# A change to a kernel

A Trainium2 kernel in Tile for eight cores. Each change is traced through the code before it is run; then its result is given, and at the end why.

## The reference

~~~python
import numpy as np
import jax
import jax.numpy as jnp
def _softmax(x, axis=-1):
    return jax.nn.softmax(x, axis=axis)
def _gelu(x):
    return jax.nn.gelu(x, approximate=True)
def _silu(x):
    return jax.nn.silu(x)
def _sigmoid(x):
    return jax.nn.sigmoid(x)
def _layernorm(x, axis=-1, eps=1e-05):
    m = jnp.mean(x, axis=axis, keepdims=True)
    v = jnp.var(x, axis=axis, keepdims=True)
    return (x - m) / jnp.sqrt(v + eps)
def _scatter_add(tgt, idx, src, axis=0):
    return tgt.at[idx].add(src)
def _segment_sum(src, seg, n):
    return jax.ops.segment_sum(src, seg, n)
kernel_name = 'mk_hybrid_d1_jaxref_r4_43a904'
def setup_float32(seed: int=0):
    np.random.seed(seed)
    _w = jnp.asarray
    def _L0_attn_a_setup():
        import jax, jax.numpy as jnp
        import numpy as np
        HIDDEN = 512
        NUM_HEADS = 16
        HEAD_DIM = HIDDEN // NUM_HEADS
        key = jax.random.key(0)
        ks = jax.random.split(key, 5)
        B, S, H = (2, 512, HIDDEN)
        qkv_bound = float(np.sqrt(6.0 / (H + 3 * H)))
        out_bound = float(np.sqrt(6.0 / (H + H)))
        return {'x': jax.random.normal(ks[0], (B, S, H), dtype=jnp.float32), 'W_qkv': jax.random.uniform(ks[1], (3 * H, H), minval=-qkv_bound, maxval=qkv_bound, dtype=jnp.float32), 'b_qkv': jnp.zeros((3 * H,), dtype=jnp.float32), 'W_out': jax.random.uniform(ks[2], (H, H), minval=-out_bound, maxval=out_bound, dtype=jnp.float32), 'b_out': jnp.zeros((H,), dtype=jnp.float32)}
    _L0_attn_a_in = _L0_attn_a_setup()
    def _L0_attn_b_setup():
        import jax, jax.numpy as jnp
        import numpy as np
        B, T, C = (4, 512, 512)
        NUM_HEADS = 16
        HEAD_SIZE = C // NUM_HEADS
        key = jax.random.key(0)
        ks = jax.random.split(key, 5)
        scale = 0.02
        return {'x': jax.random.normal(ks[0], (B, T, C), dtype=jnp.float32), 'w_qkv': jax.random.normal(ks[1], (C, 3 * NUM_HEADS * HEAD_SIZE), dtype=jnp.float32) * scale, 'b_qkv': jax.random.normal(ks[2], (3 * NUM_HEADS * HEAD_SIZE,), dtype=jnp.float32) * scale, 'w_proj': jax.random.normal(ks[3], (NUM_HEADS * HEAD_SIZE, C), dtype=jnp.float32) * scale, 'b_proj': jax.random.normal(ks[4], (C,), dtype=jnp.float32) * scale}
    _L0_attn_b_in = _L0_attn_b_setup()
    def _L0_ffn_setup():
        import jax, jax.numpy as jnp
        import numpy as np
        DIM_IN = 512
        DIM_HIDDEN = 2048
        key = jax.random.key(0)
        k_x, k_g, k_u, k_d = jax.random.split(key, 4)
        s_in = 1.0 / np.sqrt(DIM_IN)
        s_hid = 1.0 / np.sqrt(DIM_HIDDEN)
        x = jax.random.normal(k_x, (4, 512, DIM_IN), dtype=jnp.float32)
        w_gate = jax.random.uniform(k_g, (DIM_HIDDEN, DIM_IN), jnp.float32, -s_in, s_in)
        w_up = jax.random.uniform(k_u, (DIM_HIDDEN, DIM_IN), jnp.float32, -s_in, s_in)
        w_down = jax.random.uniform(k_d, (DIM_IN, DIM_HIDDEN), jnp.float32, -s_hid, s_hid)
        return {'x': x, 'w_gate': w_gate, 'w_up': w_up, 'w_down': w_down}
    _L0_ffn_in = _L0_ffn_setup()
    _d = {'L0_attn_a_x': _L0_attn_a_in['x'], 'L0_attn_a_W_qkv': _L0_attn_a_in['W_qkv'], 'L0_attn_a_b_qkv': _L0_attn_a_in['b_qkv'], 'L0_attn_a_W_out': _L0_attn_a_in['W_out'], 'L0_attn_a_b_out': _L0_attn_a_in['b_out'], 'L0_attn_b_w_qkv': _L0_attn_b_in['w_qkv'], 'L0_attn_b_b_qkv': _L0_attn_b_in['b_qkv'], 'L0_attn_b_w_proj': _L0_attn_b_in['w_proj'], 'L0_attn_b_b_proj': _L0_attn_b_in['b_proj'], 'L0_ffn_w_gate': _L0_ffn_in['w_gate'], 'L0_ffn_w_up': _L0_ffn_in['w_up'], 'L0_ffn_w_down': _L0_ffn_in['w_down']}
    _x0 = _d['L0_attn_a_x']
    _d['L0_attn_a_x'] = jax.random.normal(jax.random.fold_in(jax.random.key(0), 1), (2, 1024, 512), dtype=_x0.dtype)
    del _x0
    return _d
def reference_float32(L0_attn_a_x, L0_attn_a_W_qkv, L0_attn_a_b_qkv, L0_attn_a_W_out, L0_attn_a_b_out, L0_attn_b_w_qkv, L0_attn_b_b_qkv, L0_attn_b_w_proj, L0_attn_b_b_proj, L0_ffn_w_gate, L0_ffn_w_up, L0_ffn_w_down):
    def _L0_attn_a_ref(x, W_qkv, b_qkv, W_out, b_out):
        import jax, jax.numpy as jnp
        import numpy as np
        HIDDEN = 512
        NUM_HEADS = 16
        HEAD_DIM = HIDDEN // NUM_HEADS
        B, S, H = x.shape
        qkv = x @ W_qkv.T + b_qkv
        q, k, v = jnp.split(qkv, 3, axis=-1)
        def to_heads(t):
            return t.reshape(B, S, NUM_HEADS, HEAD_DIM).transpose(0, 2, 1, 3)
        q, k, v = (to_heads(q), to_heads(k), to_heads(v))
        scale = HEAD_DIM ** (-0.5)
        scores = jnp.einsum('bnqd,bnkd->bnqk', q, k) * scale
        causal = jnp.triu(jnp.ones((S, S), dtype=bool), k=1)
        scores = jnp.where(causal, -jnp.inf, scores)
        attn = jax.nn.softmax(scores, axis=-1)
        out = jnp.einsum('bnqk,bnkd->bnqd', attn, v)
        out = out.transpose(0, 2, 1, 3).reshape(B, S, H)
        return out @ W_out.T + b_out
    def _L0_attn_b_ref(x, w_qkv, b_qkv, w_proj, b_proj):
        import jax, jax.numpy as jnp
        import numpy as np
        B, T, C = (4, 512, 512)
        NUM_HEADS = 16
        HEAD_SIZE = C // NUM_HEADS
        b, t, c = x.shape
        h, d = (NUM_HEADS, HEAD_SIZE)
        qkv = x @ w_qkv + b_qkv
        q, k, v = jnp.split(qkv, 3, axis=-1)
        q = q.reshape(b, t, h, d).transpose(0, 2, 1, 3)
        k = k.reshape(b, t, h, d).transpose(0, 2, 1, 3)
        v = v.reshape(b, t, h, d).transpose(0, 2, 1, 3)
        scores = jnp.einsum('bhqd,bhkd->bhqk', q, k) * d ** (-0.5)
        causal = jnp.tril(jnp.ones((t, t), dtype=bool))
        scores = jnp.where(causal, scores, jnp.float32(-jnp.inf))
        attn = jax.nn.softmax(scores, axis=-1)
        out = jnp.einsum('bhqk,bhkd->bhqd', attn, v)
        out = out.transpose(0, 2, 1, 3).reshape(b, t, h * d)
        return out @ w_proj + b_proj
    def _L0_ffn_ref(x, w_gate, w_up, w_down):
        import jax, jax.numpy as jnp
        import numpy as np
        DIM_IN = 512
        DIM_HIDDEN = 2048
        gate = jnp.einsum('bsd,hd->bsh', x, w_gate)
        up = jnp.einsum('bsd,hd->bsh', x, w_up)
        gated = jax.nn.silu(gate) * up
        return jnp.einsum('bsh,dh->bsd', gated, w_down)
    x = L0_attn_a_x
    x = x + _L0_attn_a_ref(_layernorm(x, axis=-1), L0_attn_a_W_qkv, L0_attn_a_b_qkv, L0_attn_a_W_out, L0_attn_a_b_out)
    x = x + _L0_ffn_ref(_layernorm(x, axis=-1), L0_ffn_w_gate, L0_ffn_w_up, L0_ffn_w_down)
    x = x + _L0_attn_b_ref(_layernorm(x, axis=-1), L0_attn_b_w_qkv, L0_attn_b_b_qkv, L0_attn_b_w_proj, L0_attn_b_b_proj)
    x = x + _L0_ffn_ref(_layernorm(x, axis=-1), L0_ffn_w_gate, L0_ffn_w_up, L0_ffn_w_down)
    return x
_drawn_inputs = setup_float32
def setup_float32(seed=0):
    import zlib
    import numpy as np
    out = dict(_drawn_inputs(seed))
    spreads = {'L0_attn_a_b_qkv': (0.0, 0.1), 'L0_attn_a_b_out': (0.0, 0.1)}
    factors = {'L0_attn_b_b_qkv': 6.516, 'L0_attn_b_b_proj': 2.991}
    for name, (base, spread) in spreads.items():
        noise = np.random.default_rng([zlib.crc32(name.encode()), seed]).standard_normal(out[name].shape)
        drawn = base * np.exp(spread * noise) if base else spread * noise
        out[name] = jnp.asarray(drawn.astype(out[name].dtype))
    for name, factor in factors.items():
        out[name] = (out[name] * factor).astype(out[name].dtype)
    return out
def setup_inputs():
    return {k: jnp.asarray(v).astype(jnp.bfloat16) for k, v in setup_float32(0).items()}
def reference(**inputs):
    out = reference_float32(**{k: v.astype(jnp.float32) for k, v in inputs.items()})
    return jax.tree.map(lambda v: v.astype(jnp.bfloat16), out)
~~~

## The kernel

This version passes the check below.

~~~python
from concourse import mybir
import concourse.bass as bass
F32 = mybir.dt.float32
BF = mybir.dt.bfloat16
I16 = mybir.dt.int16
AF = mybir.ActivationFunctionType
ALU = mybir.AluOpType
GROUPS = [list(range(8))]
SCALE = 32 ** -0.5
def input_shard_spec():
    return {"L0_attn_a_x": ("core_a", None, None)}
def kernel(tc, ins, outs):
    nc = tc.nc
    out = outs[0]
    x = ins["L0_attn_a_x"]
    PS = bass.MemoryType.PSUM
    pid = nc.partition_id()
    seq = pid // 4
    chunk = pid % 4
    import contextlib
    es = contextlib.ExitStack()
    with es:
        con = es.enter_context(tc.tile_pool(name="con", bufs=1))
        dram = es.enter_context(tc.tile_pool(name="dram", bufs=1, space=bass.MemoryType.DRAM))
        wk = es.enter_context(tc.tile_pool(name="wk", bufs=3))
        mmp = es.enter_context(tc.tile_pool(name="mmp", bufs=3, space=PS))
        sp = es.enter_context(tc.tile_pool(name="sp", bufs=2, space=PS))
        op_ = es.enter_context(tc.tile_pool(name="op", bufs=2, space=PS))
        yp = es.enter_context(tc.tile_pool(name="yp", bufs=1, space=PS))
        ident = con.tile([128, 128], BF, name="ident")
        nc.gpsimd.memset(ident[:], 0.0)
        nc.gpsimd.affine_select(out=ident[:], in_=ident[:], pattern=[[-1, 128]], base=0, channel_multiplier=1,
                                compare_op=ALU.not_equal, fill=1.0)
        half = con.tile([128, 1], F32, name="half")
        nc.gpsimd.memset(half[:], -0.5)
        wide = con.tile([128, 4, 32], F32, name="wide")
        nc.gpsimd.memset(wide[:], -1.0)
        nc.gpsimd.affine_select(out=wide[:], in_=wide[:], pattern=[[32, 4], [1, 32]], base=0, channel_multiplier=-1,
                                compare_op=ALU.is_ge, fill=0.0)
        QB = [con.tile([128, 4, 4, 128], BF, name=f"qb{t}") for t in range(2)]
        NPD = 3
        PD = [[con.tile([128, 4, 128], BF, name=f"pd{n}{b}") for b in range(4)] for n in range(NPD)]
        nc.gpsimd.memset(QB[0][:], 0.0)
        for n in range(NPD):
            for b in range(1, 4):
                nc.gpsimd.memset(PD[n][b][:, :, 0:32 * b], 0.0)
        xs = [con.tile([128, 4, 512], BF, name=f"xs{h}") for h in range(2)]
        for n in range(4):
            nc.sync.dma_start(out=xs[0][:, n, :], in_=x[0, 128 * n:128 * n + 128, :])
        ba, bb = ins["L0_attn_a_b_qkv"], ins["L0_attn_b_b_qkv"]
        def bias_pp(src, n, name, eng):
            t = con.tile([128, n], BF, name=name + "b")
            eng.dma_start(out=t[:], in_=src.rearrange("(g p) -> p g", p=128))
            return t, con.tile([128, n], F32, name=name)
        def bias_bc(src, name, eng):
            t = con.tile([128, 512], BF, name=name)
            eng.dma_start(out=t[:], in_=src.rearrange("(o n) -> o n", o=1).broadcast_to([128, 512]))
            return t
        bqk_, bv, bo, wout = {}, {}, {}, {}
        bqk_["a"] = bias_pp(ba[0:1024], 8, "bqka", nc.scalar)
        bv["a"] = bias_bc(ba[1024:1536], "bva", nc.scalar)
        wqa = [con.tile([128, 4, 512], BF, name=f"wqa{i}") for i in range(3)]
        W = ins["L0_attn_a_W_qkv"]
        xob = con.tile([128, 2, 512], BF, name="xob")
        xv = x[0].rearrange("(t b c r) d -> c b r t d", t=2, b=4, c=4)
        nc.sync.dma_start_transpose(out=wqa[1][:], in_=W[512:1024, :])
        nc.sync.dma_start_transpose(out=wqa[0][:], in_=W[0:512, :])
        nc.sync.dma_start(out=xs[1][:], in_=x[0, 512:1024, :].rearrange("(n p) d -> p n d", p=128))
        nc.sync.dma_start_transpose(out=wqa[2][:], in_=W[1024:1536, :])
        for b in range(4):
            nc.scalar.dma_start(out=xob[32 * b:32 * b + 32, :, :], in_=xv[bass.ds(chunk, 1), b].rearrange("c r t d -> (c r) t d"))
        wout["a"] = con.tile([128, 4, 512], BF, name="wouta")
        wout["b"] = con.tile([128, 4, 512], BF, name="woutb")
        nc.sync.dma_start_transpose(out=wout["a"][:], in_=ins["L0_attn_a_W_out"][:, :])
        bo["a"] = bias_bc(ins["L0_attn_a_b_out"][:], "boa", nc.sync)
        bqk_["b"] = bias_pp(bb[0:1024], 8, "bqkb", nc.sync)
        bv["b"] = bias_bc(bb[1024:1536], "bvb", nc.sync)
        bo["b"] = bias_bc(ins["L0_attn_b_b_proj"][:], "bob", nc.sync)
        bqk = {l: v[1] for l, v in bqk_.items()}
        wg = con.tile([128, 4, 2048], BF, name="wg")
        wu = con.tile([128, 4, 2048], BF, name="wu")
        wd = con.tile([128, 16, 512], BF, name="wd")
        nc.sync.dma_start_transpose(out=wg[:], in_=ins["L0_ffn_w_gate"][:, :])
        nc.sync.dma_start_transpose(out=wu[:], in_=ins["L0_ffn_w_up"][:, :])
        nc.sync.dma_start_transpose(out=wd[:], in_=ins["L0_ffn_w_down"][:, :])
        wqb = con.tile([128, 4, 1536], BF, name="wqb")
        nc.sync.dma_start(out=wqb[:], in_=ins["L0_attn_b_w_qkv"].rearrange("(k p) n -> p k n", p=128))
        nc.sync.dma_start(out=wout["b"][:], in_=ins["L0_attn_b_w_proj"].rearrange("(k p) n -> p k n", p=128))
        now = [8000.0]
        def run(gen):
            for _ in gen:
                pass
        def sched(gens):
            ready = [0.0] * len(gens)
            conds = [None] * len(gens)
            live = list(range(len(gens)))
            while live:
                can = [i for i in live if conds[i] is None or conds[i]()]
                go = [i for i in can if ready[i] <= now[0]]
                if not go:
                    now[0] = min(ready[i] for i in can)
                    continue
                i = go[0]
                conds[i] = None
                step = next(gens[i], None)
                if step is None:
                    live.remove(i)
                elif callable(step):
                    conds[i] = step
                elif isinstance(step, tuple):
                    now[0] += step[0]
                    ready[i] = now[0] + step[1]
                else:
                    ready[i] = step
        events = {}
        def when(*names):
            yield lambda: all(n in events for n in names)
            yield max(events[n] for n in names)
        def fire(name, delay=0):
            events[name] = now[0] + delay
            return
            yield
        def layernorm(src, xT, box=None):
            st = wk.tile([128, 6], F32, name="st")
            mv = wk.tile([128, 2], F32, name="mv")
            ve = wk.tile([128, 1], F32, name="ve")
            rs = wk.tile([128, 1], F32, name="rs")
            xn = wk.tile([128, 512], BF, name="xnl", bufs=2)
            nc.vector.bn_stats(st[:], src)
            nc.vector.bn_aggr(mv[:], st[:])
            nc.vector.tensor_scalar(ve[:], mv[:, 1:2], 1e-5, None, op0=ALU.add)
            pw = nc.gpsimd.tensor_tensor(rs[:], ve[:], half[:], op=ALU.pow)
            if box is not None:
                box.append(pw)
            yield 0, 1600
            nc.vector.tensor_scalar(xn[:], src, mv[:, 0:1], rs[:], op0=ALU.subtract, op1=ALU.mult)
            yield 0, 600
            transpose4(xn[:], xT[:], nc.vector)
            yield 264, 600
        def after(cc, ins):
            for sig in cc.barrier_signals:
                tc.add_manual_dep(sig, ins.ins.name, mybir.DependencyInfo(
                    mybir.DependencyClass.NoSync, mybir.DependencyReason.DATA), reason="signal order")
        def transpose4(src, dst, eng):
            pt = mmp.tile([128, 4, 128], BF, name="pt", tag="mm")
            for k in range(4):
                nc.tensor.transpose(pt[:, k, :], src[:, 128 * k:128 * k + 128], ident[:])
            if eng is nc.scalar:
                nc.scalar.copy(dst, pt[:])
            else:
                nc.vector.tensor_copy(dst, pt[:])
        pdn = [0]
        def make_q(l, t, wq, xnT):
            ps = mmp.tile([128, 4, 128], F32, name="psq", tag="mm")
            for g in range(4):
                for k in range(4):
                    nc.tensor.matmul(ps[:, g, :], lhsT=wq(k, g), rhs=xnT(k), start=k == 0, stop=k == 3)
                yield 264, 0
            q = wk.tile([128, 4, 128], BF, name="q", bufs=2)
            nc.vector.tensor_tensor(q[:], ps[:], bqk[l][:, 0:4].unsqueeze(2).to_broadcast([128, 4, 128]), op=ALU.add)
            for j in range(4):
                sl = slice(32 * j, 32 * j + 32)
                nc.vector.tensor_copy(QB[t][sl, :, j, :], q[sl, :, :])
        def nosync(inst, earlier, why):
            tc.add_manual_dep(inst.ins, earlier.ins.name, mybir.DependencyInfo(
                mybir.DependencyClass.NoSync, mybir.DependencyReason.DATA), reason=why)
        def attention(l, t, KT, V, kbs, O, part=None, keep=None):
            units = [(g, kb) for g in range(4) for kb in kbs]
            obs, Ps = {}, {}
            opener = [None]
            def scores(u):
                g, kb = u
                b = kb - 4 * t
                s = sp.tile([128, 4, 128], F32, name="s")
                if b < 0:
                    P = wk.tile([128, 4, 128], BF, name="pf", bufs=5)
                    nc.tensor.matmul(s[:], lhsT=KT(g, kb), rhs=QB[t][:, g, :, :], start=True, stop=True)
                    nc.scalar.activation(P[:], s[:], AF.Exp, scale=SCALE)
                else:
                    if b == 0:
                        pdn[0] += 1
                    P = PD[pdn[0] % NPD][b]
                    nc.tensor.matmul(s[:, :, 32 * b:], lhsT=KT(g, kb), rhs=QB[t][:, g, :, 32 * b:], start=True, stop=True)
                    nc.scalar.activation(P[:, :, 32 * b:], s[:, :, 32 * b:], AF.Exp, scale=SCALE)
                    pm = P[:, :, 32 * b:32 * b + 32]
                    nc.vector.tensor_tensor(pm.bitcast(I16), pm.bitcast(I16), mask[:], op=ALU.bitwise_and)
                Ps[u] = P
                return 512 - 128 * max(b, 0)
            def values(u):
                g, kb = u
                gp = g // 2
                if g % 2 == 0 and kb == kbs[0]:
                    obs[gp] = op_.tile([128, 8, 33], F32, name="ob", tag="acc")
                ob, P = obs[gp], Ps.pop(u)
                for j in range(4):
                    h = 4 * g + j
                    first = h % 8 == 0 and kb == kbs[0]
                    mm = nc.tensor.matmul(ob[:, h % 8, :], lhsT=P[:, j, :], rhs=V(kb, h), start=first,
                                          stop=h % 8 == 7 and kb == kbs[-1], skip_group_check=True)
                    if first:
                        opener[0] = mm
                    elif kb == kbs[0]:
                        nosync(mm, opener[0], "bank opener")
                if g % 2 == 0 or kb != kbs[-1]:
                    return
                if keep is not None:
                    nc.vector.tensor_copy(keep[gp][:], ob[:])
                    return
                acc = ob
                if part is not None:
                    acc = part[gp]
                    nc.vector.tensor_tensor(acc[:], acc[:], ob[:], op=ALU.add)
                rc = wk.tile([128, 8], F32, name="rc")
                nc.vector.reciprocal(rc[:], acc[:, :, 32])
                nc.vector.tensor_tensor(O[:, 8 * gp:8 * gp + 8, :], acc[:, :, 0:32],
                                        rc[:].unsqueeze(2).to_broadcast([128, 8, 32]), op=ALU.mult)
            LAG = 2
            for i in range(len(units) + LAG):
                pe = act = 0
                if i < len(units):
                    n = scores(units[i])
                    pe, act = n / 1.95, (n + 61) / 1.2
                else:
                    act = 400
                if i >= LAG:
                    values(units[i - LAG])
                    pe += 100
                yield pe, max(act, 330) - pe
        def proj(l, O, res, dst):
            oT = wk.tile([128, 4, 128], BF, name="oT", bufs=2)
            yield 0, 600
            transpose4(O[:].rearrange("p h d -> p (h d)"), oT[:], nc.vector)
            yield 264, 600
            ps = mmp.tile([128, 512], F32, name="psy", tag="mm")
            for k in range(4):
                nc.tensor.matmul(ps[:], lhsT=oT[:, k, :], rhs=wout[l][:, k, :], start=k == 0, stop=k == 3)
            nc.vector.tensor_tensor(dst, ps[:], res, op=ALU.add)
            yield 1050, 800
        def ffn(xT, x1, dst, lag=2, start=0, dstart=0, before=None, name=None):
            y = None
            pend = []
            yield start
            def down():
                nonlocal y
                p, hh = pend.pop(0)
                if p == 0:
                    y = yp.tile([128, 512], F32, name="y")
                for i in range(2):
                    nc.tensor.matmul(y[:], lhsT=hh[:, i, :], rhs=wd[:, 2 * p + i, :], start=p + i == 0, stop=p == 7 and i == 1)
            for p in range(8):
                gu = mmp.tile([128, 4, 128], F32, name="gu", tag="mm")
                for w, wt in enumerate((wg, wu)):
                    for i in range(2):
                        for k in range(4):
                            nc.tensor.matmul(gu[:, 2 * w + i, :], lhsT=wt[:, k, 256 * p + 128 * i:256 * p + 128 * i + 128],
                                             rhs=xT[:, k, :], start=k == 0, stop=k == 3)
                        if (w, i) != (1, 1):
                            yield 264, 0
                th = wk.tile([128, 2, 128], F32, name="th")
                nc.scalar.activation(th[:], gu[:, 0:2, :], AF.Tanh, scale=0.5)
                sg = wk.tile([128, 2, 128], F32, name="sg")
                nc.vector.scalar_tensor_tensor(sg[:], th[:], 1.0, gu[:, 0:2, :], op0=ALU.add, op1=ALU.mult)
                hh = wk.tile([128, 2, 128], BF, name="hh", bufs=8)
                nc.vector.tensor_tensor(hh[:], sg[:], gu[:, 2:4, :], op=ALU.mult)
                yield 264, 0
                pend.append((p, hh))
                if len(pend) > lag:
                    if pend[0][0] == 0:
                        yield dstart
                        if before is not None:
                            yield from when(before)
                    down()
                    yield 525, 0
            while pend:
                if len(pend) == 1:
                    yield 0, 700
                down()
                yield 525, 0
            nc.vector.scalar_tensor_tensor(dst, y[:], 0.5, x1, op0=ALU.mult, op1=ALU.add)
            if name is not None:
                yield from fire(name)
            yield 0, 800
        def newT(n):
            return con.tile([128, 4, 128], BF, name=f"xT{n}")
        xnT = [con.tile([128, 4, 512], BF, name=f"xnT{h}") for h in range(2)]
        KTa = [con.tile([128, 4, 512], BF, name=f"kta{h}") for h in range(2)]
        Va = [con.tile([128, 4, 528], BF, name=f"va{t}") for t in range(2)]
        for t in range(2):
            nc.gpsimd.memset(Va[t][:].rearrange("p n (h d) -> p n h d", d=33)[:, :, :, 32:33], 1.0)
        nc.gpsimd.memset(QB[1][:], 0.0)
        X = [con.tile([128, 512], F32, name=f"xres{t}") for t in range(2)]
        RB = [con.tile([128, 512], F32, name=f"rb{t}") for t in range(2)]
        def prep_r(t):
            nc.gpsimd.tensor_tensor(RB[t][:], xob[:, t, :], bo["a"][:], op=ALU.add)
        def stats_a(t):
            ve = wk.tile([128, 4], F32, name="ve4", bufs=2)
            mv = [wk.tile([128, 2], F32, name="mv4", bufs=8) for n in range(4)]
            rs = wk.tile([128, 4], F32, name="rs4", bufs=2)
            for n in range(4):
                st = wk.tile([128, 6], F32, name="st")
                nc.vector.bn_stats(st[:], xs[t][:, n, :])
                nc.vector.bn_aggr(mv[n][:], st[:])
                nc.vector.tensor_scalar(ve[:, n:n + 1], mv[n][:, 1:2], 1e-5, None, op0=ALU.add)
                if n % 2:
                    nc.gpsimd.tensor_tensor(rs[:, n - 1:n + 1], ve[:, n - 1:n + 1], half[:].to_broadcast([128, 2]), op=ALU.pow)
            return mv, rs
        def norm_a(t, n, mv, rs):
            xn = wk.tile([128, 512], BF, name="xn", bufs=5)
            nc.vector.tensor_scalar(xn[:], xs[t][:, n, :], mv[n][:, 0:1], rs[:, n:n + 1], op0=ALU.subtract, op1=ALU.mult)
            return xn
        def tr_a(t, n, xn):
            transpose4(xn[:], xnT[t][:, :, 128 * n:128 * n + 128], nc.scalar)
        def xo_a(t):
            xo = wk.tile([128, 4, 128], BF, name="xo", bufs=2)
            for k in range(4):
                nc.vector.tensor_copy(xo[:, k, :].rearrange("p (b r) -> p b r", b=4),
                                      xnT[t][:, k, :].rearrange("p (b c r) -> p b c r", b=4, c=4)[:, :, bass.ds(chunk, 1), :].rearrange("p b c r -> p b (c r)"))
            return xo
        def k_a(t, eng):
            for g in range(4):
                ps = mmp.tile([128, 512], F32, name="psk", tag="mm")
                for k in range(4):
                    nc.tensor.matmul(ps[:], lhsT=wqa[1][:, k, 128 * g:128 * g + 128], rhs=xnT[t][:, k, :], start=k == 0, stop=k == 3)
                    if k == 1:
                        yield 525, 0
                if eng is nc.scalar:
                    nc.scalar.activation(KTa[t][:, g, :], ps[:], AF.Identity, bias=bqk["a"][:, 4 + g:5 + g])
                else:
                    nc.vector.tensor_scalar(KTa[t][:, g, :], ps[:], bqk["a"][:, 4 + g:5 + g], None, op0=ALU.add)
                yield 525, 0
        def v_a(t):
            for n in range(4):
                ps = mmp.tile([128, 512], F32, name="psv", tag="mm")
                for k in range(4):
                    nc.tensor.matmul(ps[:], lhsT=xnT[t][:, k, 128 * n:128 * n + 128], rhs=wqa[2][:, k, :], start=k == 0, stop=k == 3)
                    if k == 1:
                        yield 525, 0
                nc.vector.tensor_tensor(Va[t][:, n, :].rearrange("p (h d) -> p h d", d=33)[:, :, 0:32], ps[:].rearrange("p (h d) -> p h d", d=32),
                                        bv["a"][:].rearrange("p (h d) -> p h d", d=32), op=ALU.add)
                yield 525, 0
        def q_a(t, xo):
            return make_q("a", t, lambda k, g: wqa[0][:, k, 128 * g:128 * g + 128], lambda k: xo[:, k, :])
        KTf = lambda g, kb: KTa[kb // 4][:, g, 128 * (kb % 4):128 * (kb % 4) + 128]
        Vf = lambda kb, h: Va[kb // 4][:, kb % 4, 33 * h:33 * h + 33]
        KVd = [dram.tile([8, 128, 1040], BF, name=f"kvd{t}") for t in range(2)]
        Vb = Va
        ktr = [None, None]
        def kv_b(t, xT, box):
            kv = wk.tile([128, 1040], BF, name="kv", bufs=2)
            nc.gpsimd.memset(kv[:, 512:].rearrange("p (h d) -> p h d", d=33)[:, :, 32:33], 1.0)
            ps = mmp.tile([128, 4, 128], F32, name="psk2", tag="mm")
            for g in range(4):
                for k in range(4):
                    nc.tensor.matmul(ps[:, g, :], lhsT=wqb[:, k, 512 + 128 * g:640 + 128 * g], rhs=xT[:, k, :], start=k == 0, stop=k == 3)
                if g == 1:
                    yield 525, 0
            nc.vector.tensor_tensor(kv[:, 0:512].rearrange("p (g c) -> p g c", g=4), ps[:],
                                    bqk["b"][:, 4:8].unsqueeze(2).to_broadcast([128, 4, 128]), op=ALU.add)
            yield 525, 0
            ps = mmp.tile([128, 512], F32, name="psv2", tag="mm")
            for k in range(4):
                nc.tensor.matmul(ps[:], lhsT=xT[:, k, :], rhs=wqb[:, k, 1024:1536], start=k == 0, stop=k == 3)
                if k == 1:
                    yield 525, 0
            nc.vector.tensor_tensor(kv[:, 512:].rearrange("p (h d) -> p h d", d=33)[:, :, 0:32], ps[:].rearrange("p (h d) -> p h d", d=32),
                                    bv["b"][:].rearrange("p (h d) -> p h d", d=32), op=ALU.add)
            with tc.collective(replica_groups=GROUPS, shared_outs=[KVd[t][:]], sems=1) as cc:
                after(cc, box[0])
                inc = cc.remote_dma_broadcast_einops(KVd[t][:], kv[:], remote_sem=cc.sems[0], repeat="R p f -> S R p f")
                cc.wait_inc(cc.sems[0], inc, acquire=[KVd[t][:]])
            src = KVd[t][bass.ds(seq * 4, 4), :, :]
            ktr[t] = wk.tile([128, 4, 512], BF, name="ktr", bufs=2)
            nc.sync.dma_start(out=ktr[t][:], in_=src[:, :, 0:512].rearrange("i p f -> p i f"))
            for i in range(4):
                nc.sync.dma_start(out=Vb[t][32 * i:32 * i + 32, :, :],
                                  in_=KVd[t][bass.ds(seq * 4 + i, 1), :, 512:].rearrange("o (b r) f -> r (o b) f", r=32))
            nc.gpsimd.tensor_tensor(RB[t][:], X[t][:], bo["b"][:], op=ALU.add)
            yield from fire(f"kv{t}", 13000)
            yield 525, 0
            yield from make_q("b", t, lambda k, g: wqb[:, k, 128 * g:128 * g + 128], lambda k: xT[:, k, :])
        def sort_k(t):
            nc.vector.tensor_copy(KTa[t][:].rearrange("p g (b i r) -> p i (g b) r", i=4, r=32), ktr[t][:].rearrange("p i (n r) -> p i n r", r=32))
        def final(t, xT, box, **kw):
            yo = wk.tile([128, 512], BF, name="yo", bufs=2)
            yield from ffn(xT, X[t][:], yo[:], **kw)
            ya = wk.tile([128, 8, 512], BF, name="ya", bufs=1)
            with tc.collective(replica_groups=GROUPS, shared_outs=[ya[:]], sems=1) as cc:
                after(cc, box[0])
                inc = cc.remote_dma_broadcast_einops(ya[:], yo[:], remote_sem=cc.sems[0], repeat="R p f -> S p R f")
                cc.wait_inc(cc.sems[0], inc, acquire=[ya[:]])
            ov = out[:, :, :].rearrange("s (t b c r) d -> t b r s c d", t=2, b=4, c=4)
            for b in range(4):
                for s in range(2):
                    nc.sync.dma_start(out=ov[t, b, :, s], in_=ya[32 * b:32 * b + 32, 4 * s:4 * s + 4, :])
        def newO():
            return wk.tile([128, 16, 32], BF, name="O", bufs=2)
        from itertools import chain
        with tc.manual_schedule(engines={mybir.EngineType.PE, mybir.EngineType.Activation, mybir.EngineType.DVE}):
            mv, rs = stats_a(0)
            xn = [norm_a(0, n, mv, rs) for n in range(4)]
            for n in range(4):
                tr_a(0, n, xn[n])
            nc.vector.tensor_copy(bqk["a"][:], bqk_["a"][0][:])
            widei = con.tile([128, 4, 32], I16, name="widei")
            nc.vector.tensor_copy(widei[:], wide[:])
            mask = con.tile([128, 4, 32], I16, name="mask")
            for h in range(4):
                nc.vector.tensor_copy(mask[:, h, :], widei[:, bass.ds(chunk, 1), :].rearrange("p o r -> p (o r)"))
            run(k_a(0, nc.scalar))
            xo = xo_a(0)
            st1 = stats_a(1)
            def first():
                yield from q_a(0, xo)
                xn = [norm_a(1, n, *st1) for n in range(4)]
                prep_r(0)
                prep_r(1)
                fill = v_a(0)
                for n in range(4):
                    yield next(fill)
                    yield next(fill)
                    tr_a(1, n, xn[n])
                    yield 264, 0
                yield from fill
                nc.vector.tensor_copy(bqk["b"][:], bqk_["b"][0][:])
                yield from fire("v0")
                yield from k_a(1, nc.scalar)
                yield from q_a(1, xo_a(1))
                yield from v_a(1)
                yield from fire("v1")
            xT = {n: newT(n) for n in ("a0", "a1", "b0", "b1")}
            xT["f0"], xT["f1"] = xT["a0"], xT["a1"]
            box = {n: [] for n in xT}
            Op = [wk.tile([128, 8, 33], F32, name=f"op{gp}", bufs=1) for gp in range(2)]
            def att_a0():
                yield from when("v0")
                O = newO()
                yield from attention("a", 0, KTf, Vf, range(4), O)
                yield from fire("atta0")
                yield from proj("a", O, RB[0][:], X[0][:])
                yield from layernorm(X[0][:], xT["a0"])
                yield from fire("a0")
            def att_a1():
                yield from when("v1", "atta0")
                O = newO()
                yield from attention("a", 1, KTf, Vf, range(8), O)
                yield from fire("atta1")
                yield from proj("a", O, RB[1][:], X[1][:])
                yield from layernorm(X[1][:], xT["a1"])
                yield from fire("a1")
            def ffn_a0():
                yield from when("a0")
                yield from ffn(xT["a0"], X[0][:], X[0][:], lag=6, start=31000, dstart=39000, name="y0")
                yield from layernorm(X[0][:], xT["b0"], box["b0"])
                yield from kv_b(0, xT["b0"], box["b0"])
            def ffn_a1():
                yield from when("a1")
                yield from ffn(xT["a1"], X[1][:], X[1][:], before="y0", name="y1")
                yield from layernorm(X[1][:], xT["b1"], box["b1"])
                yield from kv_b(1, xT["b1"], box["b1"])
                yield from fire("q1")
            def att_b0():
                yield from when("kv0", "atta1")
                sort_k(0)
                O = newO()
                yield 0, 700
                yield from attention("b", 0, KTf, Vf, range(4), O)
                yield from fire("attb0")
                yield from proj("b", O, RB[0][:], X[0][:])
                yield from layernorm(X[0][:], xT["f0"], box["f0"])
                yield from fire("f0")
            def att_b1():
                yield from when("attb0", "q1")
                yield from attention("b", 1, KTf, Vf, range(4), None, keep=Op)
                yield from when("kv1")
                sort_k(1)
                O = newO()
                yield 0, 700
                yield from attention("b", 1, KTf, Vf, range(4, 8), O, part=Op)
                yield from proj("b", O, RB[1][:], X[1][:])
                yield from layernorm(X[1][:], xT["f1"], box["f1"])
                yield from fire("f1")
            def ffn_b0():
                yield from when("f0", "y1")
                yield from final(0, xT["f0"], box["f0"], name="z0")
            def ffn_b1():
                yield from when("f1")
                yield from final(1, xT["f1"], box["f1"], before="z0")
            sched([att_a0(), first(), att_a1(), ffn_a0(), ffn_a1(), att_b0(), att_b1(), ffn_b0(), ffn_b1()])
~~~

## The check

Each version is built for the chip and then run in the instruction-level simulator with its race detector on. The run must end, and the outputs must be finite and agree with the reference within bounds. A version can fail by a data race, a semaphore race, a deadlock, NaN or inf, wrong values, a read of memory that it has not written, or a refusal by the build. The simulator fills memory that was never written with NaN and refuses most reads of bytes that still belong to an earlier tile. Tile gives a tile its slot at its first write; tiles of one tag take their slots in the order in which the code first writes them, while other ready work may be reordered; a deadlock over slots is found when the kernel is built. The race detector takes semaphore waits and drains, with what follows from them, as order. Queue order serves between TensorE's matmuls and transposes, except in the row-tile case below; on another engine it does not order a compute instruction's write after an earlier compute instruction's read, whatever the distance. It also counts as data races, when nothing orders them, two engines on one PSUM bank and 32-partition quadrant, reads included; two matmuls from different row tiles of one tiling mode into one bank and quadrant; and two Pool instructions in which different Q7 cores both read or both write the same 16 partitions, the cores being counted from each operand's start partition. A wait on an engine's compute instruction covers its earlier compute instructions. Most reads of SBUF or PSUM bytes last written under another tensor's name are refused, padding included.

## Change 1, to the kernel above

~~~diff
--- before.py
+++ after.py
@@ -164,7 +164,7 @@
         def nosync(inst, earlier, why):
             tc.add_manual_dep(inst.ins, earlier.ins.name, mybir.DependencyInfo(
                 mybir.DependencyClass.NoSync, mybir.DependencyReason.DATA), reason=why)
-        def attention(l, t, KT, V, kbs, O, part=None, keep=None):
+        def attention(l, t, KT, V, kbs, O, part=None, keep=None, slack=0):
             units = [(g, kb) for g in range(4) for kb in kbs]
             obs, Ps = {}, {}
             opener = [None]
@@ -173,7 +173,7 @@
                 b = kb - 4 * t
                 s = sp.tile([128, 4, 128], F32, name="s")
                 if b < 0:
-                    P = wk.tile([128, 4, 128], BF, name="pf", bufs=5)
+                    P = wk.tile([128, 4, 128], BF, name="pf", bufs=6)
                     nc.tensor.matmul(s[:], lhsT=KT(g, kb), rhs=QB[t][:, g, :, :], start=True, stop=True)
                     nc.scalar.activation(P[:], s[:], AF.Exp, scale=SCALE)
                 else:
@@ -214,7 +214,7 @@
                 nc.vector.reciprocal(rc[:], acc[:, :, 32])
                 nc.vector.tensor_tensor(O[:, 8 * gp:8 * gp + 8, :], acc[:, :, 0:32],
                                         rc[:].unsqueeze(2).to_broadcast([128, 8, 32]), op=ALU.mult)
-            LAG = 2
+            LAG = 4
             for i in range(len(units) + LAG):
                 pe = act = 0
                 if i < len(units):
@@ -225,7 +225,7 @@
                 if i >= LAG:
                     values(units[i - LAG])
                     pe += 100
-                yield pe, max(act, 330) - pe
+                yield pe, max(act, 330) - pe + slack
         def proj(l, O, res, dst):
             oT = wk.tile([128, 4, 128], BF, name="oT", bufs=2)
             yield 0, 600
@@ -374,24 +374,28 @@
             for i in range(4):
                 nc.sync.dma_start(out=Vb[t][32 * i:32 * i + 32, :, :],
                                   in_=KVd[t][bass.ds(seq * 4 + i, 1), :, 512:].rearrange("o (b r) f -> r (o b) f", r=32))
-            nc.gpsimd.tensor_tensor(RB[t][:], X[t][:], bo["b"][:], op=ALU.add)
+            rb = nc.gpsimd.tensor_tensor(RB[t][:], X[t][:], bo["b"][:], op=ALU.add)
+            nosync(rb, box[0], "after the norm")
             yield from fire(f"kv{t}", 13000)
             yield 525, 0
             yield from make_q("b", t, lambda k, g: wqb[:, k, 128 * g:128 * g + 128], lambda k: xT[:, k, :])
         def sort_k(t):
             nc.vector.tensor_copy(KTa[t][:].rearrange("p g (b i r) -> p i (g b) r", i=4, r=32), ktr[t][:].rearrange("p i (n r) -> p i n r", r=32))
+        YD = [[dram.tile([8, 64, 512], BF, name=f"yd{t}{c}") for c in range(2)] for t in range(2)]
         def final(t, xT, box, **kw):
             yo = wk.tile([128, 512], BF, name="yo", bufs=2)
             yield from ffn(xT, X[t][:], yo[:], **kw)
-            ya = wk.tile([128, 8, 512], BF, name="ya", bufs=1)
-            with tc.collective(replica_groups=GROUPS, shared_outs=[ya[:]], sems=1) as cc:
+            yd = YD[t]
+            with tc.collective(replica_groups=GROUPS, shared_outs=[d[:] for d in yd], sems=2) as cc:
                 after(cc, box[0])
-                inc = cc.remote_dma_broadcast_einops(ya[:], yo[:], remote_sem=cc.sems[0], repeat="R p f -> S p R f")
-                cc.wait_inc(cc.sems[0], inc, acquire=[ya[:]])
-            ov = out[:, :, :].rearrange("s (t b c r) d -> t b r s c d", t=2, b=4, c=4)
-            for b in range(4):
+                inc = [cc.remote_dma_broadcast_einops(yd[c][:], yo[64 * c:64 * c + 64, :], remote_sem=cc.sems[c], repeat="R p f -> S R p f") for c in range(2)]
+                for c in range(2):
+                    cc.wait_inc(cc.sems[c], inc[c], acquire=[yd[c][:]])
+            ov = out[:, :, :].rearrange("s (t h b c r) d -> t h s c b (r d)", t=2, h=2, b=2, c=4)
+            for h in range(2):
                 for s in range(2):
-                    nc.sync.dma_start(out=ov[t, b, :, s], in_=ya[32 * b:32 * b + 32, 4 * s:4 * s + 4, :])
+                    eng = nc.scalar if t and s else nc.sync
+                    eng.dma_start(out=ov[t, h, s], in_=yd[h][4 * s:4 * s + 4].rearrange("c (b r) d -> c b (r d)", b=2))
         def newO():
             return wk.tile([128, 16, 32], BF, name="O", bufs=2)
         from itertools import chain
@@ -485,4 +489,4 @@
             def ffn_b1():
                 yield from when("f1")
                 yield from final(1, xT["f1"], box["f1"], before="z0")
-            sched([att_a0(), first(), att_a1(), ffn_a0(), ffn_a1(), att_b0(), att_b1(), ffn_b0(), ffn_b1()])
+            sched([att_a0(), first(), ffn_a0(), att_a1(), att_b0(), ffn_a1(), att_b1(), ffn_b0(), ffn_b1()])
~~~

### Trace

1. The diff, in order.
 - `attention` gains `slack=0`.
 - `pf` goes from 5 to 6 buffers, adding 1024 B per partition.
 - `LAG` goes from 2 to 4.
 - `slack` is added to the yield.
 - The Pool add into `RB[t]` gets a NoSync edge after `box[0]`.
 - Four DRAM tiles `YD` of `[8, 64, 512]` replace the SBUF tile `ya`, which frees 8192 B per partition.
 - The final broadcast becomes two, with two semaphores.
 - The output copies become DRAM to DRAM, one of them on the scalar queue.
 - `sched` now lists `ffn_a0` before `att_a1` and `att_b0` before `ffn_a1`.

2. `slack` has no caller, so it adds 0 everywhere. It has no effect.

3. Can `LAG = 4` exhaust `pf`? At step i, `scores(i)` runs before `values(i-4)`, so units i-4..i-1 plus the new one are live. That is at most 5 of 6 slots. The tile six earlier has had its value matmuls written already, so no slot cycle arises.

4. Can `PD` be overwritten too early? A set returns after three g groups, at least 12 units later. Its value matmuls come 4 steps after the scores, so they are earlier in the code. `pdn` is shared, but `att_a1` waits for `atta0`, `att_b0` for `atta1` and `att_b1` for `attb0`, so no two attentions interleave their increments. The memsets still cover the zero columns of all three sets.

5. PSUM: 3 + 2 + 2 + 1 = 8 banks, unchanged. `ob` is 8·33·4 = 1056 B, within one bank. For `mm`, generators can hold a tile across a yield only in `first`, the ffn chains, and `kv_b` or `make_q` inside those chains. `first` ends before `a1` can fire, and `ffn_b0` needs `f0`, hence `kv0`, so at most two hold one while a third slot serves the transposes. No deadlock shows here.

6. `nosync(rb, box[0], ...)`: `box[0]` is the Pool `pow` that `layernorm` appended before `kv_b` ran. The edge points backwards on the same engine, so there is no cycle.

7. Output shapes: `yo[64c:64c+64]` goes to `yd[c]`, 64 partitions by 512, with leading rank 8. `ov[t, h, s]` is `[4, 2, 16384]`. The source `yd[h][4s:4s+4]`, with `(b r)` split as 2·32, is the same. Partition 32·(2h+b)+r matches the old b index. Each half has its own semaphore, wait and acquire. The Trainium skill says one DMA reading what another wrote needs a completion wait; `cc.wait_inc(... acquire=[yd[c][:]])` names those bytes.

8. The reordered list. `go[0]` takes the first ready generator in list order, and an ffn step yields `264, 0`, so it is ready again at once. `ffn_a0` therefore now starves `att_a1`. Which buffer does the `ffn_a0` chain overwrite that `att_a1` reads? `Vb = Va`, and `kv_b(0)` issues `nc.sync.dma_start(out=Vb[t][32 * i:...` into `Va[0]`. `att_a1` reads `Va[0]` through `Vf` for kb 0..3 of every g. `sort_k(0)` into `KTa[0]` waits for `atta1`, but `ffn_a0` waits only for `a0`. Only the modelled clock separates the V write from those reads.

9. The clock up to `a0`. `first` starts at 8000 and fires `v0` at 8000 + 1056 + 5256 = 14312. It then has 20 steps left: 16 of 525 and 4 of 264. `att_a0` has 20 steps with 4226 of PE time. Every attention gap (74 to 300) is shorter than a step of `first`, so they alternate. `v1` fires at 14312 + 9456 + 4226 = 27994, and `atta0` at 28294.

10. `att_a1` then runs in the gaps of `proj` and `layernorm`. Full units take 477 and diagonal ones 477, 371, 330, 330. The `att_a0` waits of 600, 264+600, 1050+800, 1600, 600 and 264+600 carry the clock to about 35430, where `a0` fires. By hand, `att_a1` has then done steps 0 to 13.

11. `ffn_a0` starts at 35430, since 31000 has passed. It issues 8·4·264 = 8448 of gate/up work and 7·525 = 3675 of downs without a gap; `dstart=39000` has passed when p = 6 reaches it. This ends near 47550.
 - The 700 gap gives `att_a1` steps 14 to 16.
 - After the last down, the 800 gap gives 17 and 18.
 - The 1600 gap gives 19 to 22.
 - The 600 gap gives 23 and 24.
 - The gap after the transposes gives 25 and 26.

 Near 53505 `kv_b(0)` begins with three `525, 0` yields, which let nothing in. It then writes the collective and the copies into `Va[0]`.

12. At that point `att_a1` has written `values` up to unit 26 − 4 = 22. `units` is g-major with 8 kb each, so unit 24 is (g=3, kb=0) and unit 27 is (3, 3). Their `V(kb, h)` reads of `Va[0]` for heads 12 to 15 come at steps 28 to 31, after the copies in code order. The count falls short by five steps (27 done, 32 needed), a margin larger than rounding in these times.

13. Does some line restore the order? Tile derives dependencies from traced order: the copies wait for the earlier reads, and the later matmuls wait for the copies. The access is therefore synchronised, but with the wrong data: second-layer V in the first layer's attention for t=1. It is no race, and all bytes are written and finite. The copies depend on `X[0]` and the broadcast, not on the remaining part of `att_a1`, so no cycle follows.

14. Was it closed before the change? With `att_a1` listed ahead of `ffn_a0`, its 36 steps total about 15300 from 28294 plus the `att_a0` steps, ending in the mid-40000s. That is before `kv_b(0)`, which cannot come before about 50000.

15. Size of the error: four of 16 heads, half the rows, with 512 of 513 to 1024 keys using the V and value bias of the other layer. The biases differ by about 0.16 rms. Through `W_out` this gives an error near 0.05 on values of order 1, before the later layers. The bounds are not printed.

16. Also for `kv0`: `make_q` of t=0 follows its fire directly at high priority, and `att_b0` waits 13000 more, so `QB[0]` is written first. This place holds.

17. Weighing: the output path, slots and PSUM hold. The fault is the moved `ffn_a0`, fixed at trace time and so certain on every schedule. The forecast is finite but wrong values; the remaining doubt is the tolerance and the hand-run clock.

Verdict before the run: it gives wrong values (chance of passing: 14 in 100).

### Result

The version gave wrong values.

~~~text
AssertionError: relative error 5.400402e-02 > 2e-2
assert 0.054004024200849925 < 0.02
~~~

## Trying a fix

Steps 8 to 13 hold this fault: the relative error 5.400402e-02 against 2e-2 is `kv_b(0)` refilling `Va[0]` before `att_a1` has read it. The repair must supply `atta1` ahead of the `Vb[t]` copies; waiting there leaves the new list and the early broadcast intact.

~~~diff
--- before.py
+++ after.py
@@ -369,4 +369,5 @@
                 inc = cc.remote_dma_broadcast_einops(KVd[t][:], kv[:], remote_sem=cc.sems[0], repeat="R p f -> S R p f")
                 cc.wait_inc(cc.sems[0], inc, acquire=[KVd[t][:]])
+            yield from when("atta1")
             src = KVd[t][bass.ds(seq * 4, 4), :, :]
             ktr[t] = wk.tile([128, 4, 512], BF, name="ktr", bufs=2)
~~~

Every `Vf` read of `att_a1` is now traced before the copies into `Va[0]`, whatever the modelled clock says. `att_a1` needs nothing from `ffn_a0`, so the wait ends, and no PSUM tile is held across it. For t=1 the event has already fired, since `ffn_a1` follows `a1`. `kv0` still follows the copies. The remaining risk is a second fault in the untested output path or in slot order, which seems small. Chance of passing: 88 in 100.

The patched version passed the check.

The pass confirms that the copies into `Va[0]` came too early; the patched version was not run on a chip. The patch cures the fault: an explicit event now fixes the order. It gives up some early work: `fire("kv0", 13000)` and the layer-b query for t=0 also wait for `atta1`, though only the `Vb[0]` copies need it. `Va[1]` is already ordered by `a1`.

## Why change 1 failed

The deciding rule is that Tile builds dependencies from traced order: a read traced after an overwrite waits for it, so there is no race, only wrong data. In the original passing kernel only the `sched` order under the modelled clock, with no `when`, kept `att_a1` ahead. A chip would give wrong values too, because the program itself computes this (not run).

The trace in hindsight. The forecast was right, by the true cause. Step 12 decided it, and its count holds.

Step 1 is false: "one of them on the scalar queue". `nc.scalar if t and s` holds for t=1, s=1 at h=0 and h=1, so two of the eight copies are on it.

Step 9 is false in one clause: "Every attention gap (74 to 300) is shorter than a step of `first`". The gap of 300 exceeds the four steps of 264. Those four steps meet gaps of at most 164, so the alternation and the times stand.

Step 14 is false: "its 36 steps total about 15300 from 28294". Before the change `LAG = 2` gives 34 steps, about 14470, and `att_a1` starts when `v1` fires, at 27994; its conclusion stands.

Step 15's size was an estimate for the first layer, without a printed bound; the result gives a relative error of 0.054 at the output, against 0.02. The pass of the patched version in the simulator settles the output path and the slots there.

To carry over. When a change reorders generators under a modelled clock, list each buffer that is reused, also under an alias such as `Vb = Va`, and check that its overwrite is traced after the last read of the old data. An explicit event fixes that order; where only the clock gives it, it must be recounted for the new list.
